# A change to a kernel

A Trainium2 kernel in raw Bass. Each change is traced through the code before it is run; then its result is given, and at the end why.

## The inputs

From the reference program:

~~~python
kernel_name = 'mk_macaron_d1_jaxref_r8_ea4a94'
~~~

The reference program's inputs, by name, type and shape:

~~~text
L0_attn_x: float32 [4, 1024, 128]
L0_attn_w_down_q: float32 [64, 128]
L0_attn_w_down_kv: float32 [64, 128]
L0_attn_w_up_q: float32 [1024, 64]
L0_attn_w_up_k: float32 [1024, 64]
L0_attn_w_up_v: float32 [1024, 64]
L0_attn_w_out: float32 [128, 1024]
L0_attn_ln_scale: float32 [128]
L0_attn_ln_bias: float32 [128]
L0_ffn_Wg: float32 [8, 128, 128]
L0_ffn_Wu: float32 [8, 128, 128]
L0_ffn_Wd: float32 [8, 128, 128]
L0_ffn_Wr: float32 [128, 8]
L0_ffn_temperature: float32 [1]
~~~

## The kernel

This version passes the check below. Parts that the changes do not touch are left out, as marked.

~~~python
from contextlib import ExitStack
import numpy as np
import concourse.bass as bass
from concourse import mybir
F32 = mybir.dt.float32
F16 = mybir.dt.float16
ALU = mybir.AluOpType
ACT = mybir.ActivationFunctionType
AX = mybir.AxisListType
B, S, D = 4, 1024, 128
H, DH = 16, 64
E, I = 8, 128
P = 128
T = B * S
NT = T // P
NQ = T // 512
TB = S // P
PAIRS = H // 2
UNITS = B * PAIRS
GROUPS = UNITS // 2
HALF = H * DH // 2
# ... lines 22 to 26 left out
def rope_tables():
    inv_freq = 1.0 / 10000.0 ** (np.arange(0, DH, 2, dtype=np.float32) / DH)
    freqs = np.outer(np.arange(S, dtype=np.float32), inv_freq)
    cos = np.concatenate([np.cos(freqs), np.cos(freqs)], -1)[:, ::2]
    sin = np.concatenate([np.sin(freqs), np.sin(freqs)], -1)[:, ::2]
    return np.stack([np.tile(cos.T[:DH // 2], (4, 1)), np.tile(sin.T[:DH // 2], (4, 1))], 1).astype(np.float32)
# ... lines 33 to 35 left out
def build(nc, x, wg, wu, wd, wr, temp, wdq, wdkv, wup_in, wuv, wo, lns, lnb, rope, out):
    with ExitStack() as ctx:
        def sb(name, shape, dt=F32):
            return ctx.enter_context(nc.sbuf_tensor(name, shape, dt))
        def sem(name):
            return ctx.enter_context(nc.semaphore(name))
        ps = ctx.enter_context(nc.psum_tensor("ps", [P, 8, 512], F32))
        xg = sb("xg", [P, B + 2, TB, D])
        xs = xg[:, 1:B + 1].rearrange("p b t d -> p (b t) d")
        ident = sb("ident", [P, P])
        ident16 = sb("ident16", [P, P], F16)
        xt_hi = sb("xt_hi", [P, T], F16)
        xt_lo = sb("xt_lo", [P, T], F16)
# ... lines 49 to 53 left out
        GT = (B + 2) * TB
# ... lines 55 to 57 left out
        rstd, nmr, rstd2, rr, nmrr, rstd_1 = (
            sb(n, [P, GT]) for n in ("rstd", "minus_mean_rstd", "rstd2", "rstd_both", "minus_mean_both", "rstd_plus_1"))
        in_sbuf = sb("chain_temporaries", [P, 8, GT])
        in_psum = ps[:, 4, 0:8 * GT].rearrange("p (c n) -> p c n", c=8)
        cq_t, ckv_t = xt_hi, xt_lo
        CV = 2 * DH + 1
        cv_all = sb("cv_all", [P, NT, CV], F16)
        wc_hi = sb("wc_hi", [P, PAIRS, D], F16)
        wc_lo = sb("wc_lo", [P, PAIRS, D], F16)
        wup = sb("wup", [P, 4, 2, HALF], F16)
        wdn = sb("w_down_twice", [P, 2, 2, DH])
        lnsb = sb("lnsb", [P, 2])
        cs = sb("cs", [P, 2, S])
# ... lines 71 to 83 left out
        st_v = carve(PAIRS * DH)
        st_o = carve(PAIRS * D)
        st_r = carve(E)
        staging_end = area_at[0]
        s_x = [sem(f"x_loaded_{n}") for n in range(B)]
        s_w = [sem(n + "_loaded") for n in ("wr", "wg", "wu", "wd")]
        s_up, s_small, s_rope = sem("up_w_loaded"), sem("small_loaded"), sem("rope_loaded")
        s_id, s_idz, s_c0 = sem("ident_ready"), sem("ident_zeroed"), sem("consts_ready")
        s_hi, s_lo, s_wc = sem("w_hi_done"), sem("w_lo_done"), sem("wc_product")
        s_wch, s_wcr = sem("wc_hi_done"), sem("wc_read")
        s_uph, s_upl = sem("up_hi_done"), sem("up_lo_done")
        s_rt = sem("rtemp_done")
        x_v = x.rearrange("(n p) d -> p n d", p=P)
        split = [(st_r, wr_hi[:], wr_lo[:])] + [(st[n], *(t[:].rearrange("p e i -> p (e i)") for t in w_ffn[n]))
                                                for n in ("wg", "wu")]
        def load_sync(sp):
            def load_x(c):
                sp.dma_start(xs[:, 8 * c:8 * c + 8, :], x_v[:, 8 * c:8 * c + 8, :]).then_inc(s_x[c], 16)
            load_x(0)
            sp.dma_start(st_r, wr).then_inc(s_w[0], 16)
            sp.dma_start(st["wg"].rearrange("p (e i) -> p e i", e=E), wg.rearrange("e d i -> d e i")).then_inc(s_w[1], 16)
            sp.dma_start(st["wu"].rearrange("p (e i) -> p e i", e=E), wu.rearrange("e d i -> d e i")).then_inc(s_w[2], 16)
            load_x(1)
            sp.dma_start(wd32[:], wd.rearrange("e i d -> i e d")).then_inc(s_w[3], 16)
            load_x(2)
            load_x(3)
# ... lines 110 to 127 stand in the diff
                pool.wait_ge(s_hi, n + 1)
                nc.gpsimd.tensor_tensor(lo, src, hi, ALU.subtract).then_inc(s_lo, 1)
        def identities(pool):
            nc.gpsimd.memset(ident[:], 0.0).then_inc(s_idz, 1)
            nc.gpsimd.memset(ident16[:], 0.0).then_inc(s_idz, 1)
            pool.wait_ge(s_idz, 2)
            for m in (ident, ident16):
                nc.gpsimd.affine_select(out=m[:], in_=m[:], compare_op=ALU.not_equal, fill=1.0, base=0,
                                        pattern=[[-1, P]], channel_multiplier=1).then_inc(s_id, 1)
            pool.wait_ge(s_id, 2)
            nc.gpsimd.memset(cv_all[:, :, DH:DH + 1], 1.0).then_inc(s_c0, 1)
        def constants(v):
            nc.vector.memset(tanh_bias[:, 0:1], (0.5 - CENTER) * 0.5 / 0.1).then_inc(s_c0, 1)
            nc.vector.memset(tanh_bias[:, 1:2], (0.5 - CENTER) * 0.5 / 0.3).then_inc(s_c0, 1)
            for e in range(E):
                nc.vector.memset(rev[:, e:e + 1], float(E - e)).then_inc(s_c0, 1)
            nc.vector.memset(xg[:, 0], 0.0).then_inc(s_c0, 1)
# ... lines 145 to 168 stand in the diff
        def up_low(pool, n):
            pool.wait_ge(s_uph, n + 1)
            nc.gpsimd.tensor_tensor(wup[:, n, 1, :], st_up[:, n, :], wup[:, n, 0, :], ALU.subtract).then_inc(s_upl, 1)
        def inverse_root(link, v_eps, minus_half, root, tmp, result):
            i32 = mybir.dt.int32
            link(lambda: nc.vector.tensor_scalar(root.bitcast(i32), v_eps.bitcast(i32), -0.5, float(0x5F3759DF), ALU.mult, ALU.add))
            link(lambda: nc.vector.tensor_scalar(minus_half, v_eps, -0.5, None, ALU.mult), 2)
            for n in range(3):
                link(lambda: nc.vector.tensor_tensor(tmp, minus_half, root, ALU.mult))
                link(lambda: nc.vector.tensor_tensor(tmp, tmp, root, ALU.mult))
                link(lambda n=n: nc.vector.scalar_tensor_tensor(result if n == 2 else root, tmp, 1.5, root, ALU.add, ALU.mult))
# ... lines 180 to 188 left out
        def norm(v, g, groups, s_chain, base, s_done, home, twice=False):
            link, at = chain(v, s_chain, base)
            at_g = slice(g * TB, (g + groups) * TB)
            rt, nm, rt2, both, nmb, plus1, md = (t[:, at_g] for t in (rstd, nmr, rstd2, rr, nmrr, rstd_1, m_dif))
            ms, vs, md_, m_, var_, v_e, m_h, tm = (home[:, c, at_g] for c in range(8))
            m_e = stat6[:, at_g, 1]
            def stats(n):
                xj = xg[:, g + n // TB, n % TB, :]
                at[0] += 1
                nc.vector.bn_stats(stat6[:, g * TB + n, :], xj).then_inc(s_chain, 1)
# ... lines 199 to 201 left out
            do(lambda: nc.vector.tensor_reduce(ms, stat6[:, at_g, 1:5:3], AX.X, ALU.add))
            do(lambda: nc.vector.tensor_reduce(vs, stat6[:, at_g, 2:6:3], AX.X, ALU.add), 2)
            do(lambda: nc.vector.scalar_tensor_tensor(md, m_e, 2.0, ms, ALU.mult, ALU.subtract), 2)
            do(lambda: nc.vector.scalar_tensor_tensor(md_, m_e, 2.0, ms, ALU.mult, ALU.subtract), 3)
            do(lambda: nc.vector.tensor_scalar(m_, ms, 0.5, None, ALU.mult), 4)
            do(lambda: nc.vector.scalar_tensor_tensor(md, md_, 0.25, md, ALU.mult, ALU.mult), 2)
            do(lambda: nc.vector.scalar_tensor_tensor(var_, vs, 1.0 / D, md, ALU.mult, ALU.add))
            do(lambda: nc.vector.tensor_scalar(v_e, var_, EPS, None, ALU.add))
            inverse_root(do, v_e, m_h, rt, tm, rt)
            if twice:
                do(lambda: nc.vector.tensor_tensor(v_e, var_, rt, ALU.mult))
                do(lambda: nc.vector.tensor_tensor(v_e, v_e, rt, ALU.mult))
                do(lambda: nc.vector.tensor_scalar(v_e, v_e, EPS, None, ALU.add))
                inverse_root(do, v_e, m_h, rt2, tm, var_)
                do(lambda: nc.vector.tensor_tensor(both, var_, rt, ALU.mult))
                do(lambda: nc.vector.scalar_tensor_tensor(nmb, m_, -1.0, both, ALU.mult, ALU.mult))
            count = TB * groups + len(made)
            def last():
                assert at[0] == count, at
                v.wait_ge(s_chain, base + count)
                if twice:
                    nc.vector.tensor_scalar(plus1, rt, 1.0, None, ALU.add)
                nc.vector.scalar_tensor_tensor(nm, m_, -1.0, rt, ALU.mult, ALU.mult).then_inc(s_done, 1)
            return [lambda n=n: stats(n) for n in range(TB * groups)] + made + [last], base + count
        area_at[0] = 0
        qk = {n: carve(4 * S, F16).rearrange("p (u h n) -> p u h n", u=2, h=2) for n in ("Q1", "K1")}
        here, area_at[0] = area_at[0], big - (2 * 2 * S + TB * P)
        assert area_at[0] >= staging_end
        qk.update({n: carve(4 * S, F16).rearrange("p (u h n) -> p u h n", u=2, h=2) for n in ("Q2", "K2")})
        cx = carve(TB * P).rearrange("p (t n) -> p t n", t=TB)
        s_qz = sem("qk_zeroed")
# ... lines 233 to 253 left out
        cxt_hi = carve(S, F16).rearrange("p (t n) -> p t n", t=TB)
        cxt_lo = carve(S, F16).rearrange("p (t n) -> p t n", t=TB)
# ... lines 256 to 259 left out
        s_mf, s_mr = sem("misc_filled"), sem("misc_read")
        s_rc, s_rh, s_rl = sem("rotated_sum"), sem("rotated_hi"), sem("rotated_lo")
        s_sq, s_sk = ([[sem(f"{n}_stacked_{k}_{hd}") for hd in range(2)] for k in range(2)] for n in "qk")
        s_mm, s_mmz, s_mrow = sem("max_columns_done"), sem("max_columns_zeroed"), sem("max_row_stored")
        s_s, s_e32, s_e16, s_ea = sem("scores"), sem("exp_f32"), sem("exp_hi"), sem("exp_f32_in_place")
        s_pd, s_pp = sem("p_lo_dve"), sem("p_lo_pool")
        s_pv, s_rs, s_cx = sem("pv"), sem("row_sums_inverted"), sem("context")
        s_oh = sem("context_T_hi")
        def ffn(name, at):
            area_at[0] = at
            xn = carve(2 * 512).rearrange("p (s j d) -> p s j d", s=2, j=4)
# ... lines 271 to 275 left out
            z, th, w, fb, oh = (carve(TB * E).rearrange("p (t e) -> p t e", e=E) for _ in range(5))
            def temporaries(p):
                bank, small = (6, ps[:, 7, 256:256 + 3 * TB]) if p == 0 and not first else (5, ps[:, 4, 8 * GT:8 * GT + 3 * TB])
                parts = ps[:, bank, :].rearrange("p (c n) -> p c n", n=TB * E)
                return (parts[:, 0:2, :], parts[:, 2:4, :], *(parts[:, c, :].rearrange("p (t e) -> p t e", e=E) for c in range(4, 8)),
                        *(small[:, TB * c:TB * c + TB] for c in range(3)))
            t01 = carve(2 * TB * E).rearrange("p (a n) -> p a n", a=2)
            r1, r2, r3, r4, r5 = (carve(TB) for _ in range(5))
# ... lines 284 to 289 stand in the diff
            s_wr, s_wt = sem(name + "_w_rows"), sem(name + "_w_rows_stored")
            s_wa = [sem(f"{name}_w_on_all_{n}") for n in range(RING)]
            s_wo = [sem(f"{name}_w_rows_out_{a}") for a in range(2)]
            w_out = nc.dram_tensor(name + "_w_rows_in_dram", (B, 2, E, 512), F32).ap()
            s_g, s_u = (sem(name + n) for n in ("_gate", "_up"))
            s_si, s_gw, s_hw = sem(name + "_silu"), sem(name + "_gate_weighted"), sem(name + "_h")
# ... lines 296 to 302 stand in the diff
            def sync(sp):
                o_v = out.rearrange("(n p) d -> p n d", p=P)
                def weights_to_all(i, t, k):
                    if k % E == 0:
                        sp.wait_ge(s_wo[k // E], 16 * (t + 1))
                    if i >= RING:
                        sp.wait_ge(s_gw, i - (RING - 1))
                    row = w_out[t, k // E, k % E, :].unsqueeze(0)
# ... lines 311 to 317 left out
                def turn(t, last):
                    for k in range(16):
# ... lines 320 to 322 left out
                        if not first and t > 0 and k == 8:
                            write_out(TB * (t - 1), TB * t, 2 * t + 1)
                def end():
                    if first:
                        sp.wait_ge(s_rope, 16)
                    else:
                        write_out(TB * (B - 1), TB * (B - 1) + 4, 2 * B)
                        write_out(TB * (B - 1) + 4, TB * B, 2 * B + 1)
                        sp.wait_ge(s_out, (B + 1) * 16)
                start = [lambda: load_sync(sp)] if first else []
                return start + [lambda: rows_out(0, 0), lambda: rows_out(0, 1)], [lambda: turns(turn), end]
# ... lines 334 to 345 stand in the diff
                    for j in range(TB):
                        cols = bass.ds(p * S + P * j, P)
                        for k, (a, b) in enumerate(((xt_hi, wr_hi), (xt_hi, wr_lo), (xt_lo, wr_hi))):
                            last = nc.tensor.matmul(ps[:, 7, E * j:E * j + E], a[:, cols], b[:],
                                                    start=(j == 0 and k == 0), stop=(k == 2), skip_group_check=True)
                    last.then_inc(s_z, 1)
                def weight_rows(p, a):
                    if a == 0:
                        pe.wait_ge(s_routed, p + 1)
                        if p > 0:
                            pe.wait_ge(s_y, 2 * p)
                    else:
                        pe.wait_ge(s_wt, 2 * p + 1)
                    for j in range(4):
                        last = nc.tensor.transpose(ps[0:E, 6, P * j:P * j + P], w[:, 4 * a + j, :], ident[:])
                    last.then_inc(s_wr, 1)
                def gate_up(i, t, k):
                    e, b = k % E, k % 2
                    cols = bass.ds(t * S + 512 * (k // E), 512)
                    for w_h, w_l, bank, read, done in ((g_hi, g_lo, 0, s_si, s_g), (u_hi, u_lo, 2, s_hw, s_u)):
                        if not (t == 0 and k < 2):
                            pe.wait_ge(read, i - 1)
                        o = ps[:, bank + b, :]
                        nc.tensor.matmul(o, w_h[:, e, :], xt_hi[:, cols], start=True, stop=False)
                        nc.tensor.matmul(o, w_h[:, e, :], xt_lo[:, cols], start=False, stop=False)
                        nc.tensor.matmul(o, w_l[:, e, :], xt_hi[:, cols], start=False, stop=True).then_inc(done, 1)
                def down(i, t, k, last_turn):
# ... lines 373 to 375 left out
                    if k == E:
                        if last_turn:
                            pe.wait_ge(s_y, 2 * t + 1)
                        else:
                            pe.wait_ge(s_zr, t + 2)
                    pe.wait_ge(s_hw, i + 1)
                    for j in range(4):
                        last = nc.tensor.matmul(ps[:, 6 + k // E, P * j:P * j + P], hw[:, b, P * j:P * j + P], wd32[:, e, :],
                                                start=(e == 0 and j == 0), stop=(e == E - 1), skip_group_check=True)
                    last.then_inc(s_dn, 1)
                def turn(t, last):
                    for k in range(16):
                        i = t * 16 + k
                        t2, k2 = (t, k + 2) if k < 14 else (t + 1, k - 14)
                        ahead = k < 14 or not last
                        if ahead:
                            gate_up(i + 2, t2, k2)
                        if not last and k == 5:
                            router(t + 1)
                        down(i, t, k, last)
                        if not last and k in (1, 3):
                            transpose(t + 1, (k - 1) // 2)
# ... lines 398 to 410 stand in the diff
                return start, [lambda: pe.sem_inc(s_dn, 2), lambda: turns(turn)]
            def scalar(act):
                def normed(p, a):
                    act.wait_ge(s_rstd, min(p + 1, 3) if first else 1 + p // 3)
                    if p > 0:
                        act.wait_ge(s_xT, 2 * p + (a - 1))
                    for j in range(4):
                        n = 4 * a + j
                        xj = xg[:, bass.ds(p + 1, 1), n, :].rearrange("p b d -> p (b d)")
                        at_n = bass.ds((p + 1) * TB + n, 1)
                        last = nc.scalar.activation(xn[:, a, j, :], xj, ACT.Identity, scale=rstd[:, at_n], bias=nmr[:, at_n])
# ... lines 422 to 428 stand in the diff
                def tanh_dist(p):
                    act.wait_ge(s_th, p + 1)
                    th_ = th.rearrange("p t e -> p (t e)")
                    for m, width in enumerate((0.1, 0.3)):
                        nc.scalar.activation(t01[:, m], th_, ACT.Tanh, scale=0.5 * 0.5 / width,
                                             bias=tanh_bias[:, m:m + 1]).then_inc(s_tt, 1)
                    act.wait_ge(s_tt, 2 * p + 2)
                    nc.scalar.activation(temporaries(p)[0], t01, ACT.Abs, scale=0.5).then_inc(s_ex, 1)
                def rows(p, a):
                    act.wait_ge(s_wr, 2 * p + (a + 1))
                    nc.scalar.copy(w_rows[0:E, p % 2, a, :], ps[0:E, 6, :]).then_inc(s_wt, 1)
                def silu(i, t, k):
                    act.wait_ge(s_g, i + 1)
                    if i >= 2:
                        act.wait_ge(s_gw, i - 1)
                    nc.scalar.activation(gate[:, k % 2, :], ps[:, k % 2, :], ACT.Silu).then_inc(s_si, 1)
                def turn(t, last):
                    for k in range(16):
                        i = t * 16 + k
                        if not (last and k == 15):
                            silu(i + 1, *((t, k + 1) if k < 15 else (t + 1, 0)))
                        if first and k == 9:
                            up_high(act, t)
                        if not last:
                            if k in (0, 1):
                                normed(t + 1, k)
                            if k in (2, 4):
                                hi(t + 1, (k - 2) // 2)
                            if k == 6:
                                tanh_z(t + 1)
# ... lines 459 to 472 stand in the diff
                    for k in range(16):
                        i = t * 16 + k
                        pool.wait_ge(s_si, i + 1)
                        pool.wait_ge(s_wa[i % RING], 16 * (i // RING + 1))
                        if i >= 2:
                            pool.wait_ge(s_hw, i - 1)
                        nc.gpsimd.tensor_tensor(gw[:, k % 2, :], gate[:, k % 2, :], w_all[:, i % RING, :],
                                                ALU.mult).then_inc(s_gw, 1)
                        if first and k == 11:
                            up_low(pool, t)
                start = [lambda: identities(pool), lambda: low_halves(pool)] if first else []
                return start, [lambda: turns(turn)]
            def vector(v):
# ... lines 486 to 492 stand in the diff
                                            None, ALU.mult).then_inc(s_zr, 1)
                def wide(t):
                    return t.unsqueeze(2).broadcast_to([P, TB, E])
                def flat(t):
                    return t.rearrange("p t e -> p (t e)")
                def route(p):
                    link, at = chain(v, s_rc, p * ROUTE_LINKS)
                    abs01, ex, t0, t1, fbm, oh2, r0, r6, r7 = temporaries(p)
# ... lines 501 to 503 left out
                    idx = rev[:].unsqueeze(1).broadcast_to([P, TB, E])
                    parts = []
                    def do(make, back=1):
                        parts.append(lambda: link(make, back))
                    parts.append(lambda: v.wait_ge(s_ex, p + 1))
                    do(lambda: ts(abs01, abs01, 0.5, None, ALU.add))
                    do(lambda: nc.vector.reciprocal(ex, abs01))
                    do(lambda: ts(ex, ex, -1.0, None, ALU.add))
                    parts.append(lambda: v.wait_ge(s_zr, p + 1))
                    do(lambda: tr(r2, fb_all, AX.X, ALU.max))
                    do(lambda: stt(t1, z, Z_LOW, zone, ALU.is_ge, ALU.mult), 2)
                    do(lambda: tt(t0, fb_all, wide(r2), ALU.is_equal), 2)
                    do(lambda: stt(w, z, 0.0, t1, ALU.is_le, ALU.mult), 2)
                    do(lambda: tt(t0, t0, idx, ALU.mult), 2)
                    do(lambda: tr(r0, w, AX.X, ALU.add), 2)
# ... lines 519 to 521 left out
                    do(lambda: stt(fbm, oh, -4.0, fb_all, ALU.mult, ALU.add))
                    do(lambda: tr(r4, fbm, AX.X, ALU.max))
                    do(lambda: tt(fb, fb_all, wide(r1), ALU.mult), 2)
                    do(lambda: tt(t1, fbm, wide(r4), ALU.is_equal), 2)
                    do(lambda: tt(t1, t1, idx, ALU.mult))
                    do(lambda: tr(r5, t1, AX.X, ALU.max))
                    do(lambda: tt(t1, t1, wide(r5), ALU.is_equal))
                    do(lambda: tt(oh2, oh, t1, ALU.add))
                    do(lambda: tt(t0, fb, oh2, ALU.mult))
                    do(lambda: tt(w, w, t0, ALU.add))
                    do(lambda: tr(r6, w, AX.X, ALU.add))
                    do(lambda: ts(r6, r6, 1e-8, None, ALU.max))
                    do(lambda: nc.vector.reciprocal(r7, r6))
                    def normalized():
                        assert at[0] == ROUTE_LINKS, at
                        v.wait_ge(s_rc, p * ROUTE_LINKS + ROUTE_LINKS)
                        tt(w, w, wide(r7), ALU.mult).then_inc(s_routed, 1)
                    return parts + [normalized]
                def add_y(t, a):
                    v.wait_ge(s_dn, t * 16 + (10 if a == 0 else 2))
                    xq = xg[:, bass.ds(t + (1 - a), 1), 4 * a:4 * a + 4, :].rearrange("p b t d -> p (b t) d")
                    y_ = ps[:, 6 + a, :].rearrange("p (t d) -> p t d", d=D)
                    nc.vector.scalar_tensor_tensor(xq, y_, 0.5, xq, ALU.mult, ALU.add).then_inc(s_y, 1)
                norm_at = [0]
                def turn(t, last):
                    between, after_ = ({k: [] for k in range(16)} for _ in range(2))
                    after_[1].append((lambda: add_y(t, 1)) if t > 0 else (lambda: v.sem_inc(s_y, 1)))
                    after_[9].append(lambda: add_y(t, 0))
                    if not last:
# ... lines 551 to 554 left out
                        if t == 0:
                            jobs.append((norm(v, *((3, 2) if first else (4, 1)), s_ch, norm_at[0], s_rstd, in_psum)[0],
                                         {0: 4, 2: 4, 3: 4, 4: 4, 5: 4, 11: 5, 12: 5, 13: 5, 14: 5}))
                        for parts, n_after in jobs:
                            for k in range(16):
                                for _ in range(n_after.get(k, 0)):
                                    if parts:
                                        after_[k].append(parts.pop(0))
                            assert not parts, len(parts)
                    if first and t >= 2:
                        parts, an_at[0] = norm(v, *((1, 2) if t == 2 else (3, 1)), s_an, an_at[0], s_ann, in_psum, True)
                        parts[0] = lambda stats=parts[0]: (v.wait_ge(s_y, 2 * t + 1), stats())
                        for k in range(1, 16):
                            mine, others = [parts.pop(0) for _ in range(min(4, len(parts)))], after_[k]
                            after_[k] = []
                            if k == 1:
                                after_[k].append(others.pop(0))
                            while mine or others:
                                for some in (others, mine):
                                    if some:
                                        after_[k].append(some.pop(0))
                        assert not parts
                    if first and last:
                        for k in range(13):
                            after_[2 + k].append(lambda k=k: clear(v, k))
                    for k in range(16):
# ... lines 581 to 583 left out
                        v.wait_ge(s_gw, i + 1)
                        v.wait_ge(s_u, i + 1)
                        v.wait_ge(s_dn, i + 1)
                        nc.vector.tensor_tensor(hw[:, b, :], gw[:, b, :], ps[:, 2 + b, :], ALU.mult).then_inc(s_hw, 1)
                        for f in after_[k]:
                            f()
                def rest():
                    turns(turn)
                    add_y(B, 1)
# ... lines 593 to 604 stand in the diff
                    lo(0, 0)
                    lo(0, 1)
                    logits(0)
                    v.wait_ge(s_x[1], 16)
                    v.wait_ge(s_c0, 13)
                    norm_parts, norm_at[0] = norm(v, 2, 1, s_ch, at_, s_rstd, in_psum)
# ... lines 611 to 622 stand in the diff
            return sync, tensor, scalar, gpsimd, vector
        s_out = sem("out_written")
        s_an, s_ann = sem("attention_norm_chain"), sem("attention_norms")
        an_at = [0]
        with nc.Block() as block:
            sync, tensor, scalar, gpsimd, vector = ffn("f1", 0)
            @block.sync
            def _(sp):
                for part in sum(sync(sp), []):
                    part()
            @block.tensor
            def _(pe):
# ... lines 635 to 637 left out
            def _(act):
# ... lines 639 to 641 left out
            def _(pool):
# ... lines 643 to 645 left out
            def _(v):
                for part in sum(vector(v), []):
                    part()
        s_yr, s_yn, s_yT = sem("y_residual"), sem("yn_done"), sem("yT_done")
        s_h32 = sem("h32_done")
        s_lat, s_lhi, s_llo = sem("latents_product"), sem("latents_hi"), sem("latents_lo")
# ... lines 652 to 662 left out
        pe_order = ("axapayq apxaqay xTpqym pTxqryb xybpq rpbxqy bxPbpyqbP xpbybq bxbybpq bxbypbq bxcybpq pxncqcy rxcypq pcrxyq cxcpqy xcpcqcy").split()
        dve_order = ("aaaL aSCaa TtLm Ttrb bL rbS bPbLbPC bb bbb LbbSb bCcbL ncc rc LcrS cc LCccc").split()
        plan = {s: [letters[c].pop(0) for c in step if c not in "xypq"] for s, step in enumerate(pe_order)}
# ... lines 666 to 672 left out
        before = [letters[c].pop(0) for c in pe_start if c in letters]
        assert not any(letters.values())
        read_before = {item: n + 1 for n, item in enumerate(before)}
        after = [("OT", -1, 0, 0), ("OT", -1, 0, 1), ("OP", -1, 0, 0), ("OP", -1, 0, 1)]
# ... lines 677 to 681 left out
        def buffer_of(c):
            return ((c // 4) % 2, 2)[(c // 2) % 2], slice(512 * (c % 2), 512 * (c % 2) + 512)
# ... lines 684 to 701 left out
        with nc.Block() as block:
            @block.tensor
            def _(pe):
                late, second = tensor(pe)
                def misc(item, u, k, n, par, ot_read=None):
                    kind, off, hd, i = item
                    w, slot = u + off, (k + off) % 2
                    bank = ps[:, 6 + par, :]
                    if n >= 2:
                        pe.wait_ge(s_mr, n - 1)
                    if kind == "R":
# ... lines 713 to 717 left out
                        j0, t0 = P * ((c // 4) % 4), S * (c // 16) + 512 * half_
                        src = (cq_t, ckv_t)[kind_][:, t0:t0 + 512]
                        nc.tensor.matmul(bank, wup[:, which, 0, j0:j0 + P], src, start=True, stop=False)
                        last = nc.tensor.matmul(bank, wup[:, which, 1, j0:j0 + P], src, start=False, stop=True)
                    elif kind == "A":
# ... lines 723 to 726 left out
                        last = nc.tensor.matmul(bank, qk["Q1"][:, slot, hd, P * qt:P * qt + P],
                                                qk["K1"][:, slot, hd, 512 * kh:512 * kh + 512], start=True, stop=True)
                    elif kind == "M":
                        pe.wait_ge(s_mm, w * 2 + (hd + 1))
                        last = nc.tensor.transpose(bank[:, 0:P], mm[:, hd, :], ident[:])
                    elif kind == "OT":
                        pe.wait_ge(s_cx, u * 4 + 2)
                        for t in range(4):
                            last = nc.tensor.transpose(bank[:, P * t:P * t + P], cx[:, 4 * i + t, :], ident[:])
                    else:
                        pe.wait_ge(s_oh, u * 2 + (i + 1))
                        pe.wait_ge(s_mr, ot_read[i])
                        for t in range(4):
                            a = [c_[:, 4 * i + t, :] for c_ in (cxt_hi, cxt_lo)]
                            for m, (x_, y_) in enumerate(((0, 0), (0, 1), (1, 0))):
                                last = nc.tensor.matmul(bank[:, P * t:P * t + P], a[x_], (wc_hi, wc_lo)[y_][:, w % PAIRS, :],
                                                        start=(t == 0 and m == 0), stop=(m == 2), skip_group_check=True)
                    last.then_inc(s_mf, 1)
                def scores(u, k, s, kk):
# ... lines 746 to 748 left out
                    o = ps[:, 2 * (s % 2) + kk, :]
                    keys, qs = slice(P * kt, P * kt + P), slice(512 * qh, 512 * qh + 512)
                    nc.tensor.matmul(o, qk["K1"][:, k, hd, keys], qk["Q1"][:, k, hd, qs], start=True, stop=False)
                    return nc.tensor.matmul(o, qk["K2"][:, k, hd, keys], qk["Q2"][:, k, hd, qs], start=False, stop=True)
                def pv(u, k, s, kk):
                    kt = 2 * (s % 4) + kk
                    g = u * STEPS + s
                    latents = cv_all[:, (u // PAIRS) * TB + kt, :]
# ... lines 757 to 762 left out
                    for j in range(4):
                        c = 512 * kk + P * j
                        o = ps[:, 4 + (s // 4) % 2, (DH + 1) * j:(DH + 1) * (j + 1)]
                        first = kt == 0 and j == 0
                        nc.tensor.matmul(o, p_hi[:, s % 4, c:c + P], latents[:, 0:DH + 1], start=first, stop=False,
                                         skip_group_check=True)
                        nc.tensor.matmul(o[:, 0:DH], p_hi[:, s % 4, c:c + P], latents[:, DH + 1:CV], start=False,
                                         stop=False, skip_group_check=True)
                        last = nc.tensor.matmul(o, p_lo[:, s % 4, c:c + P], latents[:, 0:DH + 1], start=False,
                                                stop=(kt == 7), skip_group_check=True)
                    return last
                def transposes(q):
# ... lines 775 to 777 left out
                    for j in range(4):
                        last = nc.tensor.transpose(ps[:, 0, P * j:P * j + P], yn[:, q % 2, j, :], ident[:])
# ... lines 780 to 856 left out
            def _(v):
                late, second = vector(v)
                def misc(item, u, k, n, par):
                    kind, off, hd, i = item
                    w = u + off
                    bank = ps[:, 6 + par, :]
                    v.wait_ge(s_mf, n + 1)
                    if kind == "R":
# ... lines 865 to 869 left out
                        nc.vector.tensor_tensor(rb[:, c % 2, 1 - i, :], bank, sin, ALU.mult).then_inc(s_mr, 1)
                    elif kind == "A":
                        qt, kh = i // 2, i % 2
                        nc.vector.tensor_reduce(mx[:, hd, kh, qt:qt + 1], bank, AX.X, ALU.max).then_inc(s_mr, 1)
# ... lines 874 to 877 left out
                    elif kind == "M":
                        if w > 0:
                            v.wait_ge(s_mrow, (w * 2 + hd) * 16)
                        nc.vector.tensor_scalar(mt[0:8, hd, :], bank[0:8, 0:P], 1.0 / MAX_SCALE, None, ALU.mult).then_inc(s_mr, 1)
                    elif kind == "OT":
                        c_ = slice(4 * i, 4 * i + 4)
                        nc.vector.tensor_copy(cxt_hi[:, c_, :], bank.rearrange("p (t n) -> p t n", t=4)).then_inc(s_oh, 1)
                    else:
                        grp = (u + (off + PAIRS)) // PAIRS
                        xo = xg[:, bass.ds(grp, 1), 4 * i:4 * i + 4, :].rearrange("p b t d -> p (b t) d")
                        nc.vector.tensor_tensor(xo, xo, bank.rearrange("p (t d) -> p t d", d=D), ALU.add).then_inc(s_mr, 1)
                def context_low(item, u, par):
# ... lines 890 to 892 left out
                    nc.vector.tensor_tensor(cxt_lo[:, c_, :], ps[:, 6 + par, :].rearrange("p (t n) -> p t n", t=4), cxt_hi[:, c_, :],
                                            ALU.subtract).then_inc(s_mr, 1)
                def low(g, s):
                    v.wait_ge(s_ea, (g + 1) // 2)
                    v.wait_ge(s_e16, g + 1)
                    nc.vector.tensor_tensor(p_lo[:, s % 4, 0:512], ps[:, 2, :], p_hi[:, s % 4, 0:512],
                                            ALU.subtract).then_inc(s_pd, 1)
                def latents_low(q):
                    cols = slice(512 * q, 512 * q + 512)
                    for k, dst in enumerate((cq_t, ckv_t)):
                        v.wait_ge(s_lhi, 3 * q + k + 1)
                        nc.vector.tensor_tensor(dst[64:128, cols], ps[64:128, 2 + 2 * k + q % 2, :], dst[64:128, cols],
                                                ALU.subtract).then_inc(s_llo, 1)
# ... lines 906 to 908 left out
                    nc.vector.tensor_tensor(cvt[:, :, DH + 1:CV], both, cvt[:, :, 0:DH], ALU.subtract).then_inc(s_llo, 1)
                def prologue():
                    v.sem_inc(s_cx, 2)
                    norm_parts = norm(v, B, 1, s_an, an_at[0], s_ann, in_sbuf, True)[0]
# ... lines 913 to 925 left out
                def row_sums(u, grp):
# ... lines 927 to 929 left out
                    nc.vector.reciprocal(rsum, o[:, :, DH]).then_inc(s_rs, 1)
                def context(u, grp):
# ... lines 932 to 934 left out
                    nc.vector.tensor_tensor(cx[:, 4 * qh:4 * qh + 4, DH * hd:DH * hd + DH], o[:, :, 0:DH],
                                            rsum.unsqueeze(2).broadcast_to([P, 4, DH]), ALU.mult).then_inc(s_cx, 1)
# ... lines 937 to 975 left out
            def _(act):
                late, second = scalar(act)
                def exps(g, s):
# ... lines 979 to 985 left out
                    else:
                        nc.scalar.activation(p32_odd[:, (s // 2) % 2, :], ps[:, 3, :], ACT.Exp, scale=0.125).then_inc(s_e32, 1)
                        act.wait_ge(s_e16, g + 1)
                        nc.scalar.activation(ps[:, 2, :], ps[:, 2, :], ACT.Exp, scale=0.125).then_inc(s_ea, 1)
                def rot_hi(c):
# ... lines 991 to 999 left out
                    nc.scalar.copy(r_hi[:, b_, :, h_], rc[:, c % 2]).then_inc(s_rh, 1)
# ... lines 1001 to 1010 left out
                def residual(q):
                    act.wait_ge(s_yn, q + 1)
                    for n in range(4 * q, 4 * q + 4):
                        nc.scalar.activation(xs[:, n, :], xs[:, n, :], ACT.Identity, scale=rstd_1[:, TB + n:TB + n + 1],
                                             bias=nmr[:, TB + n:TB + n + 1]).then_inc(s_yr, 1)
# ... lines 1016 to 1021 left out
                def latents_high(q):
                    cols = slice(512 * q, 512 * q + 512)
                    for k, dst in enumerate((cq_t, ckv_t)):
                        act.wait_ge(s_lat, 3 * q + k + 1)
                        nc.scalar.copy(dst[:, cols], ps[:, 2 + 2 * k + q % 2, :]).then_inc(s_lhi, 1)
                    act.wait_ge(s_lat, 3 * q + 3)
                    both = ps[:, 1, 0:256].rearrange("p (t r) -> p t r", r=DH)
                    nc.scalar.copy(cv_all[:, 4 * q:4 * q + 4, 0:DH], both).then_inc(s_lhi, 1)
# ... lines 1030 to 1049 left out
            def _(pool):
                late, second = gpsimd(pool)
                def low(g, s):
                    pool.wait_ge(s_e32, g + 1)
                    pool.wait_ge(s_e16, g + 1)
                    c0, src = (512, p32_odd) if s % 2 else (0, p32_even)
                    nc.gpsimd.tensor_tensor(p_lo[:, s % 4, c0:], src[:, (s // 2) % 2, :], p_hi[:, s % 4, c0:],
                                            ALU.subtract).then_inc(s_pp, 1)
                def rot_sum(c, i):
# ... lines 1059 to 1061 left out
                    nc.gpsimd.tensor_tensor(rc[:, c % 2, i, :], ra[:, c % 2, i, :], rb[:, c % 2, i, :],
                                            (ALU.subtract, ALU.add)[i]).then_inc(s_rc, 1)
                def rot_lo(c, i):
                    pool.wait_ge(s_rh, c + 1)
                    b_, h_ = buffer_of(c)
                    nc.gpsimd.tensor_tensor(r_lo[:, b_, i, h_], rc[:, c % 2, i, :], r_hi[:, b_, i, h_],
                                            ALU.subtract).then_inc(s_rl, 1)
# ... lines 1069 to 1084 left out
            def _(sp):
                late, second = sync(sp)
                def stack(w, slot, hd, kind):
# ... lines 1088 to 1091 left out
                    hi, lo = (t[32 * head:32 * head + 32, b_].rearrange("p c n -> p (c n)") for t in (r_hi, r_lo))
# ... lines 1093 to 1096 left out
                    for name_, row, src in moves:
                        sp.dma_start(qk[name_][row:row + 64, slot, hd, :], src).then_inc((s_sq, s_sk)[kind][slot][hd], 16)
# ... lines 1099 to 1101 left out
                def prologue():
                    sp.sem_inc(s_mrow, 16)
# ... lines 1104 to 1147 left out
~~~

## The check

Each version is built for the chip and then run in the instruction-level simulator with its race detector on. The run must end, and the outputs must be finite and agree with the reference within bounds. A version can fail by a data race, a semaphore race, a deadlock, NaN or inf, wrong values, a read of memory that it has not written, or a refusal by the build. The simulator fills memory that was never written with NaN and refuses most reads of bytes that still belong to an earlier tile.

## Change 1, to the kernel above

~~~diff
--- before.py
+++ after.py
@@ -110,18 +110,18 @@
             sp.dma_start(st_up, wup_in).then_inc(s_up, 16)
             sp.dma_start(cs[:], rope).then_inc(s_rope, 16)
         def load_scalar(act):
-            act.dma_start(st_v.rearrange("p (j r) -> p j r", j=PAIRS), wuv.rearrange("(j p) r -> p j r", p=P)).then_inc(s_small, 16)
-            act.dma_start(st_o.rearrange("p (j d) -> p j d", j=PAIRS), wo.rearrange("(j p) d -> p j d", p=P)).then_inc(s_small, 16)
             act.dma_start(rtemp[:, 0:1], temp.rearrange("(p a) -> p a", a=1).broadcast_to([P, 1])).then_inc(s_small, 16)
             for r in range(2):
                 act.dma_start(wdn[:, 0, r, :], wdq).then_inc(s_small, 16)
                 act.dma_start(wdn[:, 1, r, :], wdkv).then_inc(s_small, 16)
             act.dma_start(lnsb[:, 0:1], lns.rearrange("(p a) -> p a", a=1)).then_inc(s_small, 16)
             act.dma_start(lnsb[:, 1:2], lnb.rearrange("(p a) -> p a", a=1)).then_inc(s_small, 16)
-        def high_halves(act):
-            for n, (src, hi, _) in enumerate(split):
-                act.wait_ge(s_w[n], 16)
-                nc.scalar.copy(hi, src).then_inc(s_hi, 1)
+            act.dma_start(st_v.rearrange("p (j r) -> p j r", j=PAIRS), wuv.rearrange("(j p) r -> p j r", p=P)).then_inc(s_small, 16)
+            act.dma_start(st_o.rearrange("p (j d) -> p j d", j=PAIRS), wo.rearrange("(j p) d -> p j d", p=P)).then_inc(s_small, 16)
+        def high_half(act, n):
+            src, hi, _ = split[n]
+            act.wait_ge(s_w[n], 16)
+            nc.scalar.copy(hi, src).then_inc(s_hi, 1)
         def low_halves(pool):
             for n, (src, hi, lo) in enumerate(split):
                 pool.wait_ge(s_w[n], 16)
@@ -145,24 +145,20 @@
             nc.vector.memset(xg[:, B + 1], 0.0).then_inc(s_c0, 1)
             nc.vector.memset(mm[:], 0.0).then_inc(s_mmz, 1)
         def latent_out_product(pe):
-            pe.wait_ge(s_small, 144)
-            for hh in range(2):
-                rows = slice(64 * hh, 64 * hh + 64)
-                for j in range(PAIRS):
-                    last = nc.tensor.matmul(ps[rows, 2 * hh + j // 4, D * (j % 4):D * (j % 4) + D],
-                                            st_v[rows, DH * j:DH * j + DH], st_o[rows, D * j:D * j + D],
-                                            start=True, stop=True)
-            last.then_inc(s_wc, 1)
-        wc_parts = [(slice(64 * hh, 64 * hh + 64), slice(4 * g, 4 * g + 4), 2 * hh + g) for hh in range(2) for g in range(2)]
-        def latent_out_high(act):
-            act.wait_ge(s_wc, 1)
-            for rows, js, bank in wc_parts:
-                nc.scalar.copy(wc_hi[rows, js, :], ps[rows, bank, :].rearrange("p (j d) -> p j d", d=D)).then_inc(s_wch, 1)
-        def latent_out_low(v):
-            for n, (rows, js, bank) in enumerate(wc_parts):
-                v.wait_ge(s_wch, n + 1)
-                nc.vector.tensor_tensor(wc_lo[rows, js, :], ps[rows, bank, :].rearrange("p (j d) -> p j d", d=D),
-                                        wc_hi[rows, js, :], ALU.subtract).then_inc(s_wcr, 1)
+            for g in range(2):
+                for hh in range(2):
+                    rows = slice(64 * hh, 64 * hh + 64)
+                    for j in range(4 * g, 4 * g + 4):
+                        last = nc.tensor.matmul(ps[rows, 6 + g, D * (j % 4):D * (j % 4) + D], st_v[rows, DH * j:DH * j + DH],
+                                                st_o[rows, D * j:D * j + D], start=True, stop=True)
+                last.then_inc(s_wc, 1)
+        def latent_out_high(act, g):
+            act.wait_ge(s_wc, g + 1)
+            nc.scalar.copy(wc_hi[:, 4 * g:4 * g + 4, :], ps[:, 6 + g, :].rearrange("p (j d) -> p j d", d=D)).then_inc(s_wch, 1)
+        def latent_out_low(v, g):
+            v.wait_ge(s_wch, g + 1)
+            nc.vector.tensor_tensor(wc_lo[:, 4 * g:4 * g + 4, :], ps[:, 6 + g, :].rearrange("p (j d) -> p j d", d=D),
+                                    wc_hi[:, 4 * g:4 * g + 4, :], ALU.subtract).then_inc(s_wcr, 1)
         def up_high(act, w):
             act.wait_ge(s_up, 16)
             nc.scalar.copy(wup[:, w, 0, :], st_up[:, w, :]).then_inc(s_uph, 1)
@@ -284,6 +280,7 @@
             assert area_at[0] <= at + FFN_WORDS
             first = name == "f1"
             s_ch, s_rstd = sem(name + "_norm_chain"), sem(name + "_rstd")
+            s_xnd = sem(name + "_xn_by_vector")
             s_xn, s_xT, s_xhi, s_xlo = (sem(name + n) for n in ("_xn", "_xT", "_xT_hi", "_xT_lo"))
             s_z, s_zr, s_th, s_tt, s_ex = (sem(name + n) for n in ("_logits", "_logits_read", "_tanh", "_tanh_dist", "_abs_tanh"))
             s_rc, s_routed = sem(name + "_route_chain"), sem(name + "_route_done")
@@ -296,7 +293,9 @@
             s_dn = sem(name + "_down")
             s_y = sem(name + "_y_added")
             (g_hi, g_lo), (u_hi, u_lo) = (w_ffn[n] for n in ("wg", "wu"))
-            ROUTE_LINKS = 25
+            ROUTE_LINKS, WC_AT = 25, 14
+            def transposed(p, a):
+                return 6 if first and p == 0 and a == 1 else 7
             def turns(body):
                 for t in range(B):
                     body(t, t == B - 1)
@@ -334,12 +333,12 @@
             def tensor(pe):
                 def transpose(p, a):
                     pe.wait_ge(s_xn, 2 * p + (a + 1))
-                    if a == 1:
+                    if a == 1 and not (first and p == 0):
                         pe.wait_ge(s_xlo, 2 * p + 1)
                     elif p > 0:
                         pe.wait_ge(s_y, 2 * p - 1)
                     for j in range(4):
-                        last = nc.tensor.transpose(ps[:, 7, P * j:P * j + P], xn[:, a, j, :], ident[:])
+                        last = nc.tensor.transpose(ps[:, transposed(p, a), P * j:P * j + P], xn[:, a, j, :], ident[:])
                     last.then_inc(s_xT, 1)
                 def router(p):
                     pe.wait_ge(s_xlo, 2 * p + 2)
@@ -398,13 +397,20 @@
                         if not last and k in (11, 12):
                             weight_rows(t + 1, k - 11)
                 if first:
-                    def weights_ready():
-                        pe.wait_ge(s_lo, 3)
+                    def weights_ready(n):
+                        pe.wait_ge(s_lo, n)
+                    def product():
+                        pe.wait_ge(s_small, 144)
+                        pe.wait_ge(s_xlo, 2)
+                        pe.wait_ge(s_zr, 1)
+                        latent_out_product(pe)
+                    def banks_ready():
+                        pe.wait_ge(s_wcr, 2)
                         pe.wait_ge(s_w[3], 16)
-                        pe.wait_ge(s_wcr, len(wc_parts))
                     start = [lambda: pe.sem_inc(s_dn, 2), lambda: pe.wait_ge(s_id, 2), lambda: transpose(0, 0), lambda: transpose(0, 1),
-                             lambda: pe.wait_ge(s_lo, 1), lambda: router(0), lambda: latent_out_product(pe), weights_ready,
-                             lambda: gate_up(0, 0, 0), lambda: gate_up(1, 0, 1), lambda: weight_rows(0, 0), lambda: weight_rows(0, 1)]
+                             lambda: weights_ready(1), lambda: router(0), product, lambda: weights_ready(3), lambda: gate_up(0, 0, 0),
+                             lambda: pe.wait_ge(s_wcr, 1), lambda: weight_rows(0, 0), lambda: gate_up(1, 0, 1), lambda: weight_rows(0, 1),
+                             banks_ready]
                     return start, [lambda: turns(turn)]
                 start = [lambda: transpose(0, 0), lambda: transpose(0, 1), lambda: router(0), lambda: weight_rows(0, 0),
                          lambda: weight_rows(0, 1), lambda: gate_up(0, 0, 0), lambda: gate_up(1, 0, 1), lambda: pe.wait_ge(s_wt, 2)]
@@ -422,7 +428,7 @@
                     last.then_inc(s_xn, 1)
                 def hi(p, a):
                     act.wait_ge(s_xT, 2 * p + (a + 1))
-                    nc.scalar.copy(xt_hi[:, bass.ds(p * S + 512 * a, 512)], ps[:, 7, :]).then_inc(s_xhi, 1)
+                    nc.scalar.copy(xt_hi[:, bass.ds(p * S + 512 * a, 512)], ps[:, transposed(p, a), :]).then_inc(s_xhi, 1)
                 def tanh_z(p):
                     act.wait_ge(s_zr, p + 1)
                     nc.scalar.activation(th, z, ACT.Tanh, scale=0.5).then_inc(s_th, 1)
@@ -459,14 +465,19 @@
                                 tanh_dist(t + 1)
                             if k in (11, 12):
                                 rows(t + 1, k - 11)
+                def half_normed():
+                    act.wait_ge(s_xn, 1)
+                    act.wait_ge(s_xnd, 1)
+                    act.sem_inc(s_xn, 1)
                 def tanhs():
                     tanh_z(0)
                     tanh_dist(0)
                 start = [lambda: normed(0, 0), lambda: normed(0, 1), lambda: hi(0, 0), lambda: hi(0, 1)]
                 if first:
-                    start = [lambda: load_scalar(act)] + start + [lambda: high_halves(act), lambda: act.wait_ge(s_c0, 2), tanhs,
-                                                                  lambda: latent_out_high(act), lambda: silu(0, 0, 0)]
-                    return start, [lambda: rows(0, 0), lambda: rows(0, 1), lambda: turns(turn)]
+                    start = [lambda: load_scalar(act)] + [start[0], half_normed, lambda: high_half(act, 0)] + start[2:] + [
+                        lambda: high_half(act, 1), lambda: act.wait_ge(s_c0, 2), tanhs, lambda: high_half(act, 2),
+                        lambda: latent_out_high(act, 0), lambda: latent_out_high(act, 1)]
+                    return start, [lambda: rows(0, 0), lambda: rows(0, 1), lambda: silu(0, 0, 0), lambda: turns(turn)]
                 return start + [tanhs, lambda: rows(0, 0), lambda: rows(0, 1)], [lambda: silu(0, 0, 0), lambda: turns(turn)]
             def gpsimd(pool):
                 def turn(t, last):
@@ -486,7 +497,7 @@
                 def lo(p, a):
                     v.wait_ge(s_xhi, 2 * p + (a + 1))
                     cols = bass.ds(p * S + 512 * a, 512)
-                    nc.vector.tensor_tensor(xt_lo[:, cols], ps[:, 7, :], xt_hi[:, cols], ALU.subtract).then_inc(s_xlo, 1)
+                    nc.vector.tensor_tensor(xt_lo[:, cols], ps[:, transposed(p, a), :], xt_hi[:, cols], ALU.subtract).then_inc(s_xlo, 1)
                 def logits(p):
                     v.wait_ge(s_z, p + 1)
                     nc.vector.tensor_scalar(z, ps[:, 7, 0:TB * E].rearrange("p (t e) -> p t e", e=E), rtemp[:, 0:1],
@@ -593,12 +604,19 @@
                 if not first:
                     parts, norm_at[0] = norm(v, 1, 3, s_ch, 0, s_rstd, ps[:, 6, 0:8 * GT].rearrange("p (c n) -> p c n", c=8))
                     return parts + [lambda: lo(0, 0), lambda: lo(0, 1), lambda: logits(0)] + route(0), [rest]
+                def normed_here():
+                    v.wait_ge(s_rstd, 1)
+                    for n in range(4, TB):
+                        at_n = slice(TB + n, TB + n + 1)
+                        last = nc.vector.tensor_scalar(xn[:, 1, n - 4, :], xg[:, 1, n, :], rstd[:, at_n], nmr[:, at_n], ALU.mult, ALU.add)
+                    last.then_inc(s_xnd, 1)
                 def start():
                     constants(v)
                     v.wait_ge(s_x[0], 16)
                     parts, at_ = norm(v, 1, 1, s_ch, 0, s_rstd, in_psum)
                     for f in parts:
                         f()
+                    normed_here()
                     v.wait_ge(s_small, 144)
                     nc.vector.reciprocal(rtemp[:], rtemp[:]).then_inc(s_rt, 1)
                     v.wait_ge(s_rt, 1)
@@ -611,12 +629,13 @@
                     route_parts = route(0)
                     for f in norm_parts[:TB]:
                         f()
-                    norm_parts = norm_parts[TB:]
-                    while norm_parts or route_parts:
-                        for parts in (route_parts, norm_parts):
-                            if parts:
-                                parts.pop(0)()
-                    latent_out_low(v)
+                    for n, f in enumerate(route_parts):
+                        f()
+                        if n == WC_AT:
+                            latent_out_low(v, 0)
+                    latent_out_low(v, 1)
+                    for f in norm_parts[TB:]:
+                        f()
                     for c in (2, 3):
                         v.wait_ge(s_x[c], 16)
                 return [start], [rest]
~~~

### Trace

1. The diff in order.
- `load_scalar`: `st_v`/`st_o` DMAs move last, on `s_small`. `high_halves` becomes `high_half(act, n)`, on `s_w[n]` and `s_hi`.
- `latent_out_product`: banks 0..3 become banks 6 and 7, with `s_wc` twice. High and low take `g`; `s_wch` and `s_wcr` now end at 2.
- New `s_xnd`, `WC_AT = 14`, and `transposed(p, a)`: bank 6 for f1 (0,1), else 7. It is used by `transpose`, `hi` and `lo`.
- `transpose(0,1)` in f1 drops its `s_xlo` wait.
- PE start is reordered, with `product` and `banks_ready`.
- ACT start: `half_normed` replaces `normed(0,1)`; `silu(0,0,0)` moves behind both `rows`.
- DVE: `normed_here` writes `xn[:, 1]`; route, latent-low and norm parts are reordered.

2. Does `s_small` still total 144? There are 3 DMAs for `st_v`, `st_o`, `rtemp`, 4 for `wdn` and 2 for `lnsb`: 9 × 16 = 144. Both waiters need the full count, so the order of completion does not matter.

3. `high_half(act, 0)` needs `s_w[0]`, then `hi(0,0)` and `hi(0,1)` run, then n = 1, then the tanhs, then n = 2. Increments of `s_hi` stay in order 1, 2, 3, all by ACT. Pool waits `s_hi` at n + 1 before each low half, so PE at `s_lo` 3 also has all high halves.

4. Who writes `xn[:, 1]` now? DVE: `tensor_scalar(xn[:, 1, n - 4, :], xg[:, 1, n, :], rstd..., nmr..., mult, add)` for n = 4..7, columns 12..15 of the statistics. Scalars are [P,1] fp32 in SBUF, legal on DVE. `v.wait_ge(s_rstd, 1)` is met by the write of `nm`, which itself waited for the whole chain, so both scalars are landed. This also obeys the Trainium skill's VectorE page, where a pointer scalar read behind its producer with no semaphore is stale.

5. Can PE read `xn[:, 1]` early? `normed(0,0)` brings `s_xn` to 1; ACT waits for that and for `s_xnd` 1, then `sem_inc` makes 2. `transpose(0,1)` waits 2. Could the bare increment overtake the activation and release `transpose(0,0)`? The `s_xn` 1 wait stands before it. The later value 3 comes from `normed(1,0)`. Rewriting `xn[:, 1]` in `normed(1,1)` waits `s_xT` 2, behind `transpose(0,1)`. This place holds.

6. `transpose(0,1)` goes to bank 6 with no wait. Earlier printed users of bank 6 in f1: none; `in_psum` is bank 4 and the route scratch for f1 is bank 5 plus bank 4. `hi(0,1)` waits `s_xT` 2 and reads 6, `lo(0,1)` waits `s_xhi` 2 and reads 6. The three helpers agree. For p = 1, a = 1 the bank is 7 and the `s_xlo` 3 wait remains. `router(0)` writes bank 7 after `s_xlo` 2, so the bank 7 reads by `hi(0,0)` and `lo(0,0)` are done.

7. Product: bank 6 was read by `hi(0,1)` and `lo(0,1)`, covered by `pe.wait_ge(s_xlo, 2)`. Bank 7 holds the logits, read by `logits(0)`, covered by `s_zr` 1. Are the operands loaded? `s_small` 144.

8. Does putting both partition halves in one bank hurt? For hh = 0 the rows 0:64 feed output partitions 0:64; for hh = 1, 64:128 feed 64:128. These are different row tiles in one bank but in different quadrants. The PSUM page of the Trainium skill measures the collision of row tiles for one bank × quadrant, though it also quotes a broader vendor warning about any shared bank. The measured rule does not meet this pair; some doubt stays. Each matmul is `start=True, stop=True` on its own 128 columns, and a first-matmul flag clears bits, not data, so the other product columns survive.

9. `s_wc` becomes 1 after g = 0, behind both halves, since matmuls complete in program order. ACT then reads bank 6 while PE writes bank 7: different banks. At `s_wc` 2 ACT reads bank 7. DVE low follows `s_wch` g + 1. `wc_hi[:, 4g:4g+4]` is fully filled for g = 0 and 1 on 128 partitions, the same coverage as the four old pieces.

10. Bank 6 reuse by `weight_rows(0,0)`: PE waits `s_wcr` 1, which follows the ACT read through `s_wch` 1, and `s_routed` 1. `weight_rows(0,1)` waits `s_wt` 1, after `rows(0,0)`. Bank 7 reuse by `transpose(1,0)`: `banks_ready` waits `s_wcr` 2. `gate_up(0,0,0)` and `gate_up(1,0,1)` write banks 0, 2 and 1, 3, no longer touched by the product.

11. Is bank 6 overwritten by `down(0,...)` before `rows(0,1)` has read it? `down` waits `s_hw` 1, from DVE after `s_gw` 1, from Pool after `s_si` 1. `silu(0,0,0)` now stands after `rows(0,1)` on ACT and touches PSUM bank 0; its increment on the strict FIFO follows the read. Closed by the new order.

12. Is there a wait cycle? ACT: `half_normed` needs DVE `normed_here`, which needs only the batch 0 norm. `hi` needs PE transposes; `tanhs` need `s_zr` from DVE, which needs `router(0)`, which needs `s_lo` 1, from Pool after `s_hi` 1, from ACT `high_half(0)` issued earlier. PE product then needs nothing later. DVE at n = 14 waits `s_wch` 1: ACT reaches it after the tanhs and `s_w[2]`, and PE has issued the product before its `s_lo` 3 wait. The `s_ex` wait early in the route is from the tanhs. DVE finishes the route, `s_routed` 1, then waits `s_wch` 2, again independent of routing. PE goes on to rows, ACT copies, silu(0) has `s_g` 1 from the earlier gate. No cycle appears.

13. Does route part index 14 exist? There are 25 links, two waits and `normalized`, so 28 parts; low(0) runs once. It adds nothing to `s_rc`, and norm uses `s_ch`, so both chain counts stay right. The eight stats run first and the rest after, in list order. Their bank 4 slices are disjoint: 0..383 and 384..407.

14. `act.wait_ge(s_c0, 2)` is counted by Pool as well as DVE. Could Pool's 1 plus one DVE memset pass it? ACT already passed `s_rstd` 1, which DVE reaches after all constants are issued and a chained norm, so the tanh bias is written.

15. Waiters on the old `s_wcr` 4 in omitted lines are not printed; the printed one is changed to 2. The riskiest new access is the product into banks 6 and 7, closed by `pe.wait_ge(s_xlo, 2)`, `pe.wait_ge(s_zr, 1)` and, behind it, `s_wcr` 1 and 2. With no fault found, the forecast is that the run should pass, with residual doubt over the shared-bank row tiles.

Verdict before the run: it passes the check (chance of passing: 86 in 100).

### Result

The version passed the check. It also gave the right result on a Trainium2 chip.

## Why change 1 passed

A near version failed with a semaphore race:

~~~text
SemaphoreRace: PE (I-216) waits for semaphore $155 f1_xn >= 1, which can be met by Activation (I-1279) (incremented it to 1) and also by Activation (I-1281) (incremented it to 2): on hardware the wait may pass after either.
~~~

From that version to this one:

~~~diff
--- before.py
+++ after.py
@@ -467,4 +467,5 @@
                                 rows(t + 1, k - 11)
                 def half_normed():
+                    act.wait_ge(s_xn, 1)
                     act.wait_ge(s_xnd, 1)
                     act.sem_inc(s_xn, 1)
~~~

The easiest place to break was the split of `xn` between two engines. `normed(0, 0)` on ScalarE raises `s_xn` to 1 on its last activation, while `xn[:, 1]` is now written by VectorE in `normed_here`, which signals `s_xnd`. ScalarE then raises `s_xn` to 2 with a bare `act.sem_inc(s_xn, 1)`.

PE waits for 1 before `transpose(0, 0)` and for 2 before `transpose(0, 1)`. The line that keeps this right is `act.wait_ge(s_xn, 1)`: the bare increment cannot be issued until the activation's increment has landed.

The near version lacked only that line. Its message says that the wait `f1_xn >= 1` could be met by Activation I-1279 or I-1281; likely these are the last activation and the bare increment. `act.wait_ge(s_xnd, 1)` orders VectorE's half and says nothing about the activation. The Trainium skill's PSUM page gives the chip rule: a sequencer-only increment waits only for earlier instructions to be dispatched, not completed, so PE could have read an unfinished `xn[:, 0]`. The near version on a chip: not run.

The moved product is closed too: `pe.wait_ge(s_xlo, 2)` and `pe.wait_ge(s_zr, 1)` free banks 6 and 7, and the `s_wcr` waits guard their reuse.

The trace in hindsight. The forecast was right. Step 5 decided it: it asked whether the bare increment could overtake the activation and closed that with the `s_xn` 1 wait, the line that the near version lacked.

Step 13's "so 28 parts" fits the code: 22 links are printed and `assert at[0] == ROUTE_LINKS` asks for 25, so the three left-out lines have to supply the other three; index 14 exists either way.

Step 8 left a doubt over row tiles in different quadrants of one bank; the chip run gave the right result with that layout. Step 15 rested on unseen waiters of `s_wcr`; the pass shows that none hung.

To carry over. When a bare sequencer increment follows an engine instruction that raises the same semaphore, check that it is ordered after that instruction's own increment, for example by a wait of the issuing engine for it, or after the wait that counts that increment; a wait on another engine's semaphore gives neither order unless that semaphore's increment itself comes after one of them.
